# Four pre-LayerNorm graph layers over a dense adjacency matrix, per batch

A Trainium2 kernel in Tile, and a series of changes to it. Each change is traced through the code, then its result is given.

Each batch passes through four graph layers, and the outer loop steps two generators in turn: `layer0` of batch b and `rest` (layers 1 to 3) of batch b-1. DMAs on `nc.sync` bring `x` and eight row blocks of the adjacency matrix into SBUF; the tensor engine transposes the blocks and runs all matmuls into PSUM tiles of the tags `big` and `acc`, two slots each. ScalarE, VectorE and GpSimd normalise, mask, evacuate and combine, and the result `z` leaves by DMA. All tiles come from tagged slots of the pools `const`, `adjp`, `work`, `small` and `psum`. The semaphores between writers and readers, and the release of each slot, are derived from the accesses that the code makes to each tile.

## The inputs

The reference program's inputs, by name, type and shape:

~~~text
x: float32 [16, 1024, 128]
adj: float32 [16, 1024, 1024]
nodemask: bool [16, 1024]
L0_gnn_W0: float32 [128, 128]
L0_gnn_b0: float32 [128]
L0_gnn_W1: float32 [128, 128]
L0_gnn_b1: float32 [128]
L0_gnn_W2: float32 [128, 128]
L0_gnn_b2: float32 [128]
L1_gnn_W1: float32 [128, 256]
L1_gnn_b1: float32 [256]
L1_gnn_W2: float32 [256, 128]
L1_gnn_b2: float32 [128]
L1_gnn_eps: float32 [1]
L2_gnn_W: float32 [128, 128]
L2_gnn_a: float32 [256]
L3_gnn_W_w: float32 [128, 128]
L3_gnn_W_b: float32 [128]
L3_gnn_A: float32 [128, 128]
L3_gnn_ig_w: float32 [1, 256]
L3_gnn_ig_b: float32 [1]
L3_gnn_fg_w: float32 [1, 256]
L3_gnn_fg_b: float32 [1]
L3_gnn_og_w: float32 [1, 256]
L3_gnn_og_b: float32 [1]
~~~

## The kernel

This version passes the check below.

~~~python
from contextlib import ExitStack
import concourse.bass as bass
import concourse.tile as tile
from concourse import mybir
from concourse.masks import make_identity
from concourse._compat import with_exitstack
F32 = mybir.dt.float32
U8 = mybir.dt.uint8
AF = mybir.ActivationFunctionType
ALU = mybir.AluOpType
AX = mybir.AxisListType
P = 128
N = 1024
NB = N // P
D = 128
HALF = 512
LN_EPS = 1e-5
NORM_EPS = 1e-12
FLOOR = 1e-30
@with_exitstack
def tile_adj_preln(
    ctx: ExitStack,
    tc: tile.TileContext,
    x: bass.AP,
    adj: bass.AP,
    nodemask: bass.AP,
    L0_W0: bass.AP,
    L0_b0: bass.AP,
    L0_W1: bass.AP,
    L0_b1: bass.AP,
    L0_W2: bass.AP,
    L0_b2: bass.AP,
    L1_W1: bass.AP,
    L1_b1: bass.AP,
    L1_W2: bass.AP,
    L1_b2: bass.AP,
    L1_eps: bass.AP,
    L2_W: bass.AP,
    L2_a: bass.AP,
    L3_W_w: bass.AP,
    L3_W_b: bass.AP,
    L3_A: bass.AP,
    L3_ig_w: bass.AP,
    L3_ig_b: bass.AP,
    L3_fg_w: bass.AP,
    L3_fg_b: bass.AP,
    L3_og_w: bass.AP,
    L3_og_b: bass.AP,
    out: bass.AP,
):
    nc = tc.nc
    B = x.shape[0]
    H = L1_W1.shape[1]
    NH = H // P
    const = ctx.enter_context(tc.tile_pool(name="const", bufs=1))
    adjp = ctx.enter_context(tc.tile_pool(name="adjp", bufs=1))
    work = ctx.enter_context(tc.tile_pool(name="work", bufs=1))
    small = ctx.enter_context(tc.tile_pool(name="small", bufs=4))
    psum = ctx.enter_context(tc.tile_pool(name="psum", bufs=2, space=bass.MemoryType.PSUM))
    def load(b):
        a_in = []
        xt = work.tile([P, NB, D], F32, tag="x", name=f"x_{b}", bufs=3)
        nc.sync.dma_start(xt, x[b].rearrange("(c p) d -> p c d", p=P))
        for c in range(NB):
            t = adjp.tile([P, N], F32, tag="adjN", name=f"adjN_{b}_{c}", bufs=10)
            nc.sync.dma_start(t, adj[b, c * P : (c + 1) * P, :])
            a_in.append(t)
        return xt, a_in
    loaded = {0: load(0)}
    ident = const.tile([P, P], F32, name="ident")
    make_identity(nc, ident)
    ones = const.tile([P, 1], F32, name="ones")
    nc.vector.memset(ones, 1.0)
    half = const.tile([P, 1], F32, name="half")
    nc.vector.memset(half, 0.5)
    mhalf = const.tile([P, NB], F32, name="mhalf")
    nc.vector.memset(mhalf, -0.5)
    floor = const.tile([P, 1], F32, name="floor")
    nc.vector.memset(floor, FLOOR)
    def load_const(name, shape, src):
        t = const.tile(shape, F32, name=name)
        with nc.allow_non_contiguous_dma(reason="small parameters, once"):
            nc.scalar.dma_start(t, src)
        return t
    def row(name, src, n=D):
        return load_const(name, [P, n], src.partition_broadcast(P))
    w0 = [load_const(f"w0_{i}", [D, D], w) for i, w in enumerate((L0_W0, L0_W1, L0_W2))]
    b0 = [row(f"b0_{i}", v) for i, v in enumerate((L0_b0, L0_b1, L0_b2))]
    w11 = load_const("w11", [D, H], L1_W1)
    b11 = load_const("b11", [P, NH], L1_b1.rearrange("(c p) -> p c", p=P))
    w12 = load_const("w12", [P, NH, D], L1_W2.rearrange("(c p) d -> p c d", p=P))
    b12 = row("b12", L1_b2)
    eps1 = row("eps1", L1_eps, 1)
    w2 = load_const("w2", [D, D], L2_W)
    a1col = load_const("a1col", [D, 1], L2_a[0:D].rearrange("(p o) -> p o", o=1))
    a2row = row("a2row", L2_a[D : 2 * D])
    w3 = load_const("w3", [D, D], L3_W_w)
    wb3row = row("wb3row", L3_W_b)
    wb3col = load_const("wb3col", [D, 1], L3_W_b.rearrange("(p o) -> p o", o=1))
    am = load_const("am", [D, D], L3_A)
    gw = const.tile([P, 2, 3], F32, name="gw")
    gb = const.tile([P, 3], F32, name="gb")
    with nc.allow_non_contiguous_dma(reason="small parameters, once"):
        for g, (w, v) in enumerate(((L3_ig_w, L3_ig_b), (L3_fg_w, L3_fg_b), (L3_og_w, L3_og_b))):
            nc.scalar.dma_start(gw[:, :, g : g + 1], w.rearrange("o (c p) -> p c o", p=P))
            nc.scalar.dma_start(gb[:, g : g + 1], v.partition_broadcast(P))
    R = B * NB
    mask8 = const.tile([R, P], U8, name="mask8")
    nc.scalar.dma_start(mask8, nodemask.rearrange("b (c p) -> (b c) p", p=P))
    maskf = const.tile([R, P], F32, name="maskf")
    nc.vector.tensor_copy(maskf, mask8)
    maskT = const.tile([P, R], F32, name="maskT")
    def big(name):
        return psum.tile([P, N], F32, tag="big", name=name)
    def acc_tile(name):
        return psum.tile([P, N], F32, tag="acc", name=name)
    pm = big("pm")
    nc.tensor.transpose(pm[:, :R], maskf, ident[:R, :R])
    nc.vector.tensor_copy(maskT, pm[:, :R])
    eps1p = const.tile([P, 1], F32, name="eps1p")
    nc.vector.tensor_scalar_add(eps1p, eps1, 1.0)
    ident_e = const.tile([P, P], F32, name="ident_e")
    nc.vector.tensor_scalar_mul(ident_e, ident, eps1p)
    pw = big("pw")
    nc.tensor.transpose(pw[:, 0:D], w2, ident)
    nc.tensor.transpose(pw[:, D : 2 * D], w3, ident)
    nc.tensor.transpose(pw[:, 2 * D : 3 * D], am, ident)
    w2T = const.tile([D, D], F32, name="w2T")
    nc.vector.tensor_copy(w2T, pw[:, 0:D])
    w3T = const.tile([D, D], F32, name="w3T")
    nc.vector.tensor_copy(w3T, pw[:, D : 2 * D])
    asym = const.tile([D, D], F32, name="asym")
    nc.vector.tensor_add(asym, pw[:, 2 * D : 3 * D], am)
    a1bc = const.tile([D, P], F32, name="a1bc")
    nc.vector.tensor_copy(a1bc, a1col.to_broadcast([D, P]))
    pa = big("pa")
    nc.tensor.matmul(pa[:, 0:P], w2T, a1bc, start=True, stop=True)
    wa1 = const.tile([D, P], F32, name="wa1")
    nc.vector.tensor_copy(wa1, pa[:, 0:P])
    def wt(name, shape=(P, N)):
        return work.tile(list(shape), F32, tag="w4", name=name, bufs=11)
    def nodes(name):
        return wt(name, (P, NB, D))
    def chunk(name):
        return work.tile([P, N], F32, tag="chunk", name=name, bufs=5)
    def sm(name, shape):
        return small.tile(list(shape), F32, tag=name.split("_")[0], name=name)
    def flat(t):
        return t.rearrange("p c d -> p (c d)")
    def by_block(t):
        return t.rearrange("p (c d) -> p c d", d=D)
    def per_node(t):
        return t[:, :, None].to_broadcast([P, NB, D])
    def per_feature(t):
        return t[:, None, :].to_broadcast([P, NB, D])
    def power(dst, src):
        nc.gpsimd.tensor_tensor(dst, src, mhalf, op=ALU.pow)
    def to_features(k, src):
        ps = big(f"psT{k}")
        for c in range(NB):
            nc.tensor.transpose(ps[:, c * P : (c + 1) * P], src[:, c, :], ident)
        return ps
    def to_nodes(k, src):
        ps = big(f"psN{k}")
        for c in range(NB):
            nc.tensor.transpose(ps[:, c * P : (c + 1) * P], src[:, c * P : (c + 1) * P], ident)
        return by_block(ps)
    def project(k, srcT, w):
        ps = big(f"psP{k}")
        for c in range(NB):
            nc.tensor.matmul(
                ps[:, c * D : (c + 1) * D], srcT[:, c * P : (c + 1) * P], w, start=True, stop=True
            )
        return by_block(ps)
    def wide(ps, lhsT, rhs, start=True, stop=True):
        for s in range(0, N, HALF):
            r = rhs if rhs.shape[1] == HALF else rhs[:, s : s + HALF]
            nc.tensor.matmul(ps[:, s : s + HALF], lhsT, r, start=start, stop=stop)
    def layernorm_relu(k, xt):
        st = sm(f"st_{k}", [P, NB, 6])
        mv = sm(f"mv_{k}", [P, NB, 2])
        for c in range(NB):
            nc.vector.bn_stats(st[:, c, :], xt[:, c, :])
        for c in range(NB):
            nc.vector.bn_aggr(mv[:, c, :], st[:, c, :])
        ve = sm(f"ve_{k}", [P, NB])
        nc.vector.tensor_scalar_add(ve, mv[:, :, 1], LN_EPS)
        rstd = sm(f"rstd_{k}", [P, NB])
        power(rstd, ve)
        hn = work.tile([P, NB, D], F32, tag="hn", name=f"hn_{k}", bufs=2)
        for c in range(NB):
            nc.vector.tensor_scalar(
                hn[:, c, :], xt[:, c, :], mv[:, c, 0:1], rstd[:, c : c + 1],
                op0=ALU.subtract, op1=ALU.mult,
            )
        nc.scalar.activation(flat(hn), flat(hn), AF.Relu)
        return hn
    def pipelined(first, second, lag=1):
        made = {}
        for j in range(NB + lag):
            if j < NB:
                made[j] = first(j)
            if j >= lag:
                second(j - lag, made.pop(j - lag))
            yield
    def layer0(b, st):
        xt, a_in = loaded.pop(b)
        st["x"], st["adjN"] = xt, a_in
        hn = layernorm_relu(f"{b}_0", xt)
        yield
        ps = to_features(f"{b}_0", hn)
        hT = wt(f"hT_{b}_0")
        nc.scalar.copy(hT, ps)
        yield
        su = sm(f"su_{b}", [P, NB])
        aT = []
        for c in range(NB):
            pt = big(f"pt_{b}_{c}")
            for r in range(NB):
                nc.tensor.transpose(pt[:, r * P : (r + 1) * P], a_in[r][:, c * P : (c + 1) * P], ident)
            t = adjp.tile([P, N], F32, tag="adjT", name=f"adjT_{b}_{c}", bufs=16)
            nc.scalar.activation(t, pt, AF.Copy, accum_out=su[:, c : c + 1])
            aT.append(t)
            yield
        st["adjT"], st["su"] = aT, su
        for i in range(3):
            k = f"{b}_{i}"
            pp = project(k, hT, w0[i])
            h = nodes(f"h_{k}")
            nc.vector.tensor_add(h, pp, per_feature(b0[i]))
            sq = nodes(f"sq_{k}")
            nc.scalar.activation(flat(sq), flat(h), AF.Square)
            ss = sm(f"ss_{k}", [P, NB])
            nc.vector.reduce_sum(ss, sq, axis=AX.X)
            nc.vector.tensor_scalar_max(ss, ss, NORM_EPS * NORM_EPS)
            rn = sm(f"rn_{k}", [P, NB])
            power(rn, ss)
            nh = nodes(f"nh_{k}")
            nc.vector.tensor_mul(nh, h, per_node(rn))
            yield
            ps = to_features(f"n{k}", nh)
            nhT = wt(f"nhT_{k}")
            nc.scalar.copy(nhT, ps)
            yield
            acc = acc_tile(f"acc0_{k}")
            def cos(j):
                pc = big(f"pc_{k}_{j}")
                wide(pc, nhT[:, j * P : (j + 1) * P], nhT)
                ew = chunk(f"ew_{k}_{j}")
                nc.vector.tensor_mul(ew, pc, aT[j])
                return ew
            def gather(j, ew):
                wide(acc, h[:, j, :], ew, start=(j == 0), stop=(j == NB - 1))
            yield from pipelined(cos, gather, lag=2)
            hT = wt(f"hT_{b}_{i + 1}")
            nc.scalar.activation(hT, acc, AF.Relu if i < 2 else AF.Copy)
            yield
        po = to_nodes(f"{b}_0", hT)
        nc.vector.tensor_add(xt, po, xt)
        yield
    def layer1(b, st):
        xt, a_in = st["x"], st.pop("adjN")
        k = f"{b}_1"
        hn = layernorm_relu(k, xt)
        yield
        acc = acc_tile(f"acc1_{b}")
        for j in range(NB):
            wide(acc, hn[:, j, :], a_in[j], start=(j == 0), stop=False)
            yield
        for j in range(NB):
            nc.tensor.matmul(
                acc[:, j * P : (j + 1) * P], hn[:, j, :], ident_e, start=False, stop=(j % 4 == 3)
            )
        g = wt(f"g_{b}")
        nc.scalar.copy(g, acc)
        yield
        y1 = []
        for c in range(NH):
            py = big(f"py_{b}_{c}")
            wide(py, w11[:, c * P : (c + 1) * P], g)
            y = wt(f"y1_{b}_{c}")
            nc.scalar.activation(y, py, AF.Relu, bias=b11[:, c : c + 1])
            y1.append(y)
            yield
        py2 = big(f"py2_{b}")
        for j in range(NB):
            for c in range(NH):
                nc.tensor.matmul(
                    py2[:, j * D : (j + 1) * D], y1[c][:, j * P : (j + 1) * P], w12[:, c, :],
                    start=(c == 0), stop=(c == NH - 1),
                )
        y2 = nodes(f"y2_{b}")
        nc.vector.tensor_add(y2, by_block(py2), per_feature(b12))
        nc.vector.tensor_mul(y2, y2, per_node(maskT[:, b * NB : (b + 1) * NB]))
        nc.vector.tensor_add(xt, xt, y2)
        yield
    def layer2(b, st):
        xt, aT, su = st["x"], st["adjT"], st.pop("su")
        k = f"{b}_2"
        hn = layernorm_relu(k, xt)
        yield
        ps = to_features(k, hn)
        hnT = wt(f"hnT_{k}")
        nc.scalar.copy(hnT, ps)
        yield
        pp = project(k, hnT, w2)
        h = nodes(f"h_{k}")
        nc.vector.tensor_copy(h, pp)
        p1 = big(f"p1_{b}")
        wide(p1, wa1, hnT)
        s1 = wt(f"s1_{b}")
        nc.scalar.copy(s1, p1)
        ha = nodes(f"ha_{b}")
        nc.vector.tensor_mul(ha, h, per_feature(a2row))
        s2 = sm(f"s2_{b}", [P, NB])
        nc.vector.reduce_sum(s2, ha, axis=AX.X)
        hs = sm(f"hs_{b}", [P, D])
        nc.vector.reduce_sum(hs, h.rearrange("p c d -> p d c"), axis=AX.X)
        yield
        acc = acc_tile(f"acc2_{b}")
        ws = wt(f"ws_{b}")
        def weights(j):
            e = chunk(f"e2_{b}_{j}")
            nc.scalar.activation(e, s1, AF.Tanh, bias=s2[:, j : j + 1])
            nc.scalar.activation(e, e, AF.Exp)
            w = chunk(f"w2_{b}_{j}") if j else ws
            nc.vector.scalar_tensor_tensor(w, aT[j], 0.0, e, op0=ALU.is_gt, op1=ALU.mult)
            return w
        def gather(j, w):
            wide(acc, h[:, j, :], w, start=(j == 0), stop=False)
            if j:
                nc.gpsimd.tensor_add(ws, ws, w)
        yield from pipelined(weights, gather, lag=2)
        wide(acc, hs, floor.to_broadcast([P, HALF]), start=False, stop=True)
        nT = wt(f"nT_{b}")
        nc.scalar.copy(nT, acc)
        pd = big(f"pd_{b}")
        for j in range(NB):
            nc.tensor.matmul(pd[:, j : j + 1], ws[:, j * P : (j + 1) * P], ones, start=True, stop=True)
        yield
        alone = sm(f"alone_{b}", [P, NB])
        nc.vector.tensor_scalar(alone, su, 0.0, None, op0=ALU.is_equal)
        kept = nodes(f"kept_{b}")
        nc.gpsimd.tensor_mul(kept, hn, per_node(alone))
        den = sm(f"den_{b}", [P, NB])
        nc.vector.tensor_scalar_add(den, pd[:, 0:NB], FLOOR * N)
        rden = sm(f"rden_{b}", [P, NB])
        nc.vector.reciprocal(rden, den)
        nc.vector.tensor_scalar(alone, alone, -1.0, 1.0, op0=ALU.mult, op1=ALU.add)
        nc.vector.tensor_mul(rden, rden, alone)
        po = to_nodes(k, nT)
        o = nodes(f"o_{b}")
        nc.vector.tensor_mul(o, po, per_node(rden))
        nc.gpsimd.tensor_add(xt, xt, kept)
        nc.vector.tensor_add(xt, xt, o)
        yield
    def layer3(b, st):
        xt, aT = st["x"], st.pop("adjT")
        k = f"{b}_3"
        hn = layernorm_relu(k, xt)
        yield
        ps = to_features(k, hn)
        hnT = wt(f"hnT_{k}")
        nc.scalar.copy(hnT, ps)
        yield
        ph = big(f"ph_{b}")
        wide(ph, w3T, hnT)
        hT = wt(f"h3T_{b}")
        nc.scalar.activation(hT, ph, AF.Identity, bias=wb3col)
        pp = project(k, hnT, w3T)
        h = nodes(f"h_{k}")
        nc.vector.tensor_add(h, pp, per_feature(wb3row))
        yield
        pg = big(f"pg_{b}")
        wide(pg, asym, hT)
        gT = wt(f"gT_{b}")
        nc.scalar.copy(gT, pg)
        yield
        acc = acc_tile(f"acc3_{b}")
        def attend(j):
            pe = big(f"pe_{b}_{j}")
            wide(pe, gT[:, j * P : (j + 1) * P], hT)
            e = chunk(f"e3_{b}_{j}")
            nc.vector.scalar_tensor_tensor(e, aT[j], 0.0, pe, op0=ALU.is_gt, op1=ALU.mult)
            top = sm(f"top_{b}_{j}", [P, 1])
            nc.vector.tensor_reduce(top, e, axis=AX.X, op=ALU.max, negate=True)
            s = sm(f"sum_{b}_{j}", [P, 1])
            nc.scalar.activation(e, e, AF.Exp, bias=top, accum_out=s)
            w = chunk(f"w3_{b}_{j}")
            nc.gpsimd.tensor_mul(w, e, aT[j])
            rs = sm(f"rs_{b}_{j}", [P, 1])
            nc.vector.reciprocal(rs, s)
            hs = sm(f"hsc_{b}_{j}", [P, D])
            nc.vector.tensor_scalar_mul(hs, h[:, j, :], rs)
            return w, hs
        def gather(j, w_hs):
            wide(acc, w_hs[1], w_hs[0], start=(j == 0), stop=(j == NB - 1))
        yield from pipelined(attend, gather, lag=2)
        hpT = wt(f"hpT_{b}")
        nc.scalar.activation(hpT, acc, AF.Relu)
        yield
        pgt = big(f"pgt_{b}")
        for j in range(NB):
            for c, src in enumerate((hnT, hpT)):
                nc.tensor.matmul(
                    pgt[:, j * 3 : (j + 1) * 3], src[:, j * P : (j + 1) * P], gw[:, c, :],
                    start=(c == 0), stop=(c == 1),
                )
        gate = sm(f"gate_{b}", [P, NB, 3])
        nc.vector.tensor_add(
            gate, pgt[:, 0 : 3 * NB].rearrange("p (c g) -> p c g", g=3),
            gb[:, None, :].to_broadcast([P, NB, 3]),
        )
        nc.scalar.activation(gate, gate, AF.Tanh, scale=0.5)
        nc.vector.tensor_scalar(gate, gate, 0.5, 0.5, op0=ALU.mult, op1=ALU.add)
        pn = to_nodes(k, hpT)
        z = nodes(f"z_{b}")
        nc.vector.tensor_mul(z, pn, per_node(gate[:, :, 0]))
        zf = nodes(f"zf_{b}")
        nc.gpsimd.tensor_mul(zf, hn, per_node(gate[:, :, 1]))
        nc.vector.tensor_add(z, z, zf)
        nc.scalar.activation(flat(z), flat(z), AF.Tanh, scale=0.5)
        nc.scalar.activation(flat(z), flat(z), AF.Tanh, scale=0.5, bias=half)
        nc.vector.tensor_mul(z, z, per_node(gate[:, :, 2]))
        nc.vector.tensor_add(z, z, xt)
        nc.scalar.dma_start(out[b].rearrange("(c p) d -> p c d", p=P), z)
        yield
    def rest(b, st):
        yield from layer1(b, st)
        yield from layer2(b, st)
        yield from layer3(b, st)
    behind = iter(())
    for b in range(B + 1):
        ahead, state = iter(()), {}
        if b < B:
            if b + 1 < B:
                loaded[b + 1] = load(b + 1)
            ahead = layer0(b, state)
        going = [ahead, behind]
        while going:
            for g in list(going):
                if next(g, going) is going:
                    going.remove(g)
        behind = rest(b, state) if b < B else iter(())
_INS = [
    "x", "adj", "nodemask",
    "L0_gnn_W0", "L0_gnn_b0", "L0_gnn_W1", "L0_gnn_b1", "L0_gnn_W2", "L0_gnn_b2",
    "L1_gnn_W1", "L1_gnn_b1", "L1_gnn_W2", "L1_gnn_b2", "L1_gnn_eps",
    "L2_gnn_W", "L2_gnn_a",
    "L3_gnn_W_w", "L3_gnn_W_b", "L3_gnn_A",
    "L3_gnn_ig_w", "L3_gnn_ig_b", "L3_gnn_fg_w", "L3_gnn_fg_b", "L3_gnn_og_w", "L3_gnn_og_b",
]
def kernel(**inputs):
    import numpy as _np
    import concourse.bacc as _bacc
    import concourse.tile as _tile
    from concourse import mybir as _mybir
    from concourse.bass_utils import run_bass_kernel_spmd as _run
    nc = _bacc.Bacc("TRN2", target_bir_lowering=False, num_devices=1)
    arrays, args = {}, []
    for name in _INS:
        a = _np.ascontiguousarray(inputs[name])
        if a.dtype == _np.bool_:
            a = a.view(_np.uint8)
        arrays[f"in_{name}_dram"] = a
        args.append(nc.dram_tensor(f"in_{name}_dram", a.shape, _mybir.dt.from_np(a.dtype), kind="ExternalInput").ap())
    shape = tuple(inputs["x"].shape)
    args.append(nc.dram_tensor("out_0_dram", shape, _mybir.dt.float32, kind="ExternalOutput").ap())
    with _tile.TileContext(nc) as tc:
        tile_adj_preln(tc, *args)
    r = _run(nc, [arrays], core_ids=[0])
    return r.results[0]["out_0_dram"]
~~~

## The check

Each version is built for the chip and then run in the instruction-level simulator with its race detector on. The run must end, and the outputs must be finite and agree with the reference within bounds. A version can fail by a data race (a PSUM bank conflict among them), a semaphore race, a deadlock, NaN or inf, wrong values, a read of memory that it has not written, or a refusal by the build. The simulator fills memory that was never written with NaN and refuses most reads of bytes that still belong to an earlier tile. Tile gives a tile its slot at its first write; tiles of one tag take their slots in the order in which the code first writes them, while other ready work may be reordered; a deadlock over slots is found when the kernel is built.

## Change 1, to the kernel above

~~~diff
--- before.py
+++ after.py
@@ -229,7 +229,7 @@
             h = nodes(f"h_{k}")
             nc.vector.tensor_add(h, pp, per_feature(b0[i]))
             sq = nodes(f"sq_{k}")
-            nc.scalar.activation(flat(sq), flat(h), AF.Square)
+            nc.gpsimd.tensor_mul(sq, h, h)
             ss = sm(f"ss_{k}", [P, NB])
             nc.vector.reduce_sum(ss, sq, axis=AX.X)
             nc.vector.tensor_scalar_max(ss, ss, NORM_EPS * NORM_EPS)
@@ -251,7 +251,7 @@
                 return ew
             def gather(j, ew):
                 wide(acc, h[:, j, :], ew, start=(j == 0), stop=(j == NB - 1))
-            yield from pipelined(cos, gather, lag=2)
+            yield from pipelined(cos, gather)
             hT = wt(f"hT_{b}_{i + 1}")
             nc.scalar.activation(hT, acc, AF.Relu if i < 2 else AF.Copy)
             yield
@@ -291,7 +291,7 @@
                 )
         y2 = nodes(f"y2_{b}")
         nc.vector.tensor_add(y2, by_block(py2), per_feature(b12))
-        nc.vector.tensor_mul(y2, y2, per_node(maskT[:, b * NB : (b + 1) * NB]))
+        nc.gpsimd.tensor_mul(y2, y2, per_node(maskT[:, b * NB : (b + 1) * NB]))
         nc.vector.tensor_add(xt, xt, y2)
         yield
     def layer2(b, st):
@@ -311,7 +311,7 @@
         s1 = wt(f"s1_{b}")
         nc.scalar.copy(s1, p1)
         ha = nodes(f"ha_{b}")
-        nc.vector.tensor_mul(ha, h, per_feature(a2row))
+        nc.gpsimd.tensor_mul(ha, h, per_feature(a2row))
         s2 = sm(f"s2_{b}", [P, NB])
         nc.vector.reduce_sum(s2, ha, axis=AX.X)
         hs = sm(f"hs_{b}", [P, D])
@@ -421,22 +421,24 @@
         nc.vector.tensor_add(z, z, zf)
         nc.scalar.activation(flat(z), flat(z), AF.Tanh, scale=0.5)
         nc.scalar.activation(flat(z), flat(z), AF.Tanh, scale=0.5, bias=half)
-        nc.vector.tensor_mul(z, z, per_node(gate[:, :, 2]))
+        nc.gpsimd.tensor_mul(z, z, per_node(gate[:, :, 2]))
         nc.vector.tensor_add(z, z, xt)
         nc.scalar.dma_start(out[b].rearrange("(c p) d -> p c d", p=P), z)
         yield
     def rest(b, st):
         yield from layer1(b, st)
+        if b + 2 < B:
+            pass
         yield from layer2(b, st)
         yield from layer3(b, st)
     behind = iter(())
     for b in range(B + 1):
         ahead, state = iter(()), {}
         if b < B:
-            if b + 1 < B:
-                loaded[b + 1] = load(b + 1)
+            if b not in loaded:
+                loaded[b] = load(b)
             ahead = layer0(b, state)
-        going = [ahead, behind]
+        going = [behind, ahead]
         while going:
             for g in list(going):
                 if next(g, going) is going:
~~~

The change moves four elementwise operations to `nc.gpsimd`, shortens the lag in `layer0` to one, issues `load(b)` in its own iteration and steps `behind` before `ahead`. Two things are to be checked: whether the `adjN` tiles of `load(b)` get slots without a circular wait on `layer1`, and whether `w4`, `chunk` and `big` tiles, in their new first-write order, always find a slot that can be freed.

`adjN` has 10 slots and a batch fills 8. Tiles c = 0, 1 of batch b take the two slots that batch b-1 leaves; c = 2 to 7 need tile c-2 of batch b-1, last read by `wide(acc, hn[:, j, :], a_in[j], start=(j == 0), stop=False)` in `layer1`. The code reaches the first transposes of batch b after j = 1. Matmuls j = 2 to 5 write an `acc` tile that has its slot and read nothing of batch b, so they are ready and go before the waiting transposes.

In `w4`, `layer0` keeps at most two tiles live and `rest` four (`hnT`, `h3T`, `h`, `gT`; `layer1` keeps `NH`, at most 2 for the room that `w11` and `w12` have): six of 11. In `chunk`, `rest` peaks at two older `w`, one `e` and the new `w`, beside one waiting `ew`: five of 5. In `big`, only `pd` outlives a `yield` and `layer0` uses one at a time: two of 2. The moved multiplies touch SBUF tiles only.

Verdict: it passes the check.

Result: the version passed the check.

## Change 2, on top of change 1

~~~diff
--- before.py
+++ after.py
@@ -311,7 +311,7 @@
         s1 = wt(f"s1_{b}")
         nc.scalar.copy(s1, p1)
         ha = nodes(f"ha_{b}")
-        nc.gpsimd.tensor_mul(ha, h, per_feature(a2row))
+        nc.vector.tensor_mul(ha, h, per_feature(a2row))
         s2 = sm(f"s2_{b}", [P, NB])
         nc.vector.reduce_sum(s2, ha, axis=AX.X)
         hs = sm(f"hs_{b}", [P, D])
@@ -427,16 +427,14 @@
         yield
     def rest(b, st):
         yield from layer1(b, st)
-        if b + 2 < B:
-            pass
         yield from layer2(b, st)
         yield from layer3(b, st)
     behind = iter(())
     for b in range(B + 1):
         ahead, state = iter(()), {}
         if b < B:
-            if b not in loaded:
-                loaded[b] = load(b)
+            if b + 1 < B:
+                loaded[b + 1] = load(b + 1)
             ahead = layer0(b, state)
         going = [behind, ahead]
         while going:
~~~

The change returns the `ha` multiply to `nc.vector`, drops an empty branch in `rest` and issues `load(b + 1)` one iteration early, with `behind` still stepped before `ahead`. Two things are to be checked: whether the ten `adjN` slots serve the early loads without a circular wait on `layer0` and `layer1`, and whether the three `x` slots cover every batch whose `xt` is still in use.

With 10 `adjN` slots, tiles 0 and 1 of batch b+1 need tiles 6 and 7 of batch b-1, read last by `layer1` in trip b. Tiles 2 to 7 need tiles 0 to 5 of batch b, read by the transposes of `layer0` in trip b and by `wide(acc, hn[:, j, :], a_in[j], start=(j == 0), stop=False)` in trip b+1. None of these readers uses batch b+1. In trip b+1 the first transposes of that batch are coded after j = 1, but matmuls j = 2 to 5 fill an `acc` tile that has its slot, so they are ready and go first. Only loads use `nc.sync`, so in its queue a waiting load can hold back later loads alone.

In trip b, `rest` uses the `x` tile of batch b-1, `layer0` that of batch b, and the load fills that of batch b+1: three of 3 slots. The slot comes from batch b-2, whose last reader, `nc.vector.tensor_add(z, z, xt)`, stands in trip b-1. The output DMA reads `z`, not `xt`.

Verdict: it passes the check.

Result: the version passed the check.

## Change 3, on top of change 2

~~~diff
--- before.py
+++ after.py
@@ -75,7 +75,7 @@
     nc.vector.memset(half, 0.5)
     mhalf = const.tile([P, NB], F32, name="mhalf")
     nc.vector.memset(mhalf, -0.5)
-    floor = const.tile([P, 1], F32, name="floor")
+    floor = const.tile([P, HALF], F32, name="floor")
     nc.vector.memset(floor, FLOOR)
     def load_const(name, shape, src):
         t = const.tile(shape, F32, name=name)
@@ -311,7 +311,7 @@
         s1 = wt(f"s1_{b}")
         nc.scalar.copy(s1, p1)
         ha = nodes(f"ha_{b}")
-        nc.vector.tensor_mul(ha, h, per_feature(a2row))
+        nc.gpsimd.tensor_mul(ha, h, per_feature(a2row))
         s2 = sm(f"s2_{b}", [P, NB])
         nc.vector.reduce_sum(s2, ha, axis=AX.X)
         hs = sm(f"hs_{b}", [P, D])
~~~

The change widens `floor` from one column to `HALF` columns, leaving its use in `layer2` as written, and moves the `ha` multiply to `nc.gpsimd`. Two things are to be checked: whether all pools together still fit in each SBUF partition with the larger `floor`, and whether `floor.to_broadcast([P, HALF])` is a valid `HALF`-column operand when `floor` already has that shape.

`floor` grows from 4 bytes a partition, padded to 32, to 2048. Beside it `const` holds twenty tiles of 512 bytes (10240), ten small ones at 32 (320), `mask8` at 128, `w11` and `w12` at 8 x H, and `maskT` at 32 x B. With H at least 128 and B at least 1, `const` with `floor` included needs 13792 or more. `adjp` takes 26 tiles of 4096 (106496) and `work` 21 (86016). `small` keeps four buffers of 17 tags, 1760 x 4 = 7040. The Trainium skill's page "SBUF — State Buffer" gives 224 KiB less 16 KiB of scratch, 212992 bytes. After the first three pools at most 6688 remain, fewer than `small` needs. The 2016 added bytes are fewer than 7040, so the shortage falls on this last SBUF pool.

The broadcast asks for the shape that `floor` already has, and `rhs.shape[1] == HALF` makes `wide` take it whole. The `ha` operands all lie in SBUF. The kernel is refused because `small` has no room.

Verdict: the build refuses it.

Result: the version was refused by the build.

~~~text
ValueError: Not enough space for pool "small" with 6.875 kb per partition, max_allocated=0 in MemoryType.SB. There was 4.90625 kb per partition left
  Pool allocated at kernel.py:58
  line 470, in kernel: tile_adj_preln(tc, *args)
~~~

## Change 4, on top of change 2

~~~diff
--- before.py
+++ after.py
@@ -62,7 +62,7 @@
         xt = work.tile([P, NB, D], F32, tag="x", name=f"x_{b}", bufs=3)
         nc.sync.dma_start(xt, x[b].rearrange("(c p) d -> p c d", p=P))
         for c in range(NB):
-            t = adjp.tile([P, N], F32, tag="adjN", name=f"adjN_{b}_{c}", bufs=10)
+            t = adjp.tile([P, N], F32, tag="adjN", name=f"adjN_{b}_{c}", bufs=11)
             nc.sync.dma_start(t, adj[b, c * P : (c + 1) * P, :])
             a_in.append(t)
         return xt, a_in
@@ -311,7 +311,7 @@
         s1 = wt(f"s1_{b}")
         nc.scalar.copy(s1, p1)
         ha = nodes(f"ha_{b}")
-        nc.vector.tensor_mul(ha, h, per_feature(a2row))
+        nc.gpsimd.tensor_mul(ha, h, per_feature(a2row))
         s2 = sm(f"s2_{b}", [P, NB])
         nc.vector.reduce_sum(s2, ha, axis=AX.X)
         hs = sm(f"hs_{b}", [P, D])
~~~

The change raises the `adjN` buffers from ten to eleven and moves the `ha` multiply in `layer2` from `nc.vector` to `nc.gpsimd`. Two things are to be checked: whether all pools together still fit in each SBUF partition with the additional `adjN` slot, and whether the `ha` multiply has only SBUF operands and is complete before `reduce_sum` reads `ha`.

One more `adjN` slot is one more tile of 1024 fp32 values, 4096 bytes a partition, so `adjp` holds 11 + 16 tiles, 110592 bytes. `const` holds twenty tiles of 512 (10240), eleven padded to 32 (352), `mask8` at 128, `w11` and `w12` at 8 x H, and `maskT` at 32 x B: at least 11776 with H at least 128. `work` holds 3 + 11 + 5 + 2 tiles, 86016. `small` has 17 tags, 1760 bytes together, times four: 7040. A partition offers 224 KiB less 16 KiB of descriptor scratch, about 212,800 bytes. The first three pools leave at most about 4,400, which is less than 7040. Since 4096 is below 7040, the growth eats only into the share of `small`, opened last of the SBUF pools.

`ha`, `h` and `a2row` are tiles of `work` and `const`, so GpSimd can reach them. `nc.vector.reduce_sum(s2, ha, axis=AX.X)` reads what the multiply writes, and that dependency puts a semaphore between the two engines. The place that breaks is the allocation of `small`.

Verdict: the build refuses it.

Result: the version was refused by the build.

~~~text
ValueError: Not enough space for pool "small" with 6.875 kb per partition, max_allocated=0 in MemoryType.SB. There was 2.875 kb per partition left
  Pool allocated at kernel.py:58
  line 470, in kernel: tile_adj_preln(tc, *args)
~~~

## Change 5, on top of change 1

~~~diff
--- before.py
+++ after.py
@@ -75,7 +75,7 @@
     nc.vector.memset(half, 0.5)
     mhalf = const.tile([P, NB], F32, name="mhalf")
     nc.vector.memset(mhalf, -0.5)
-    floor = const.tile([P, 1], F32, name="floor")
+    floor = const.tile([P, HALF], F32, name="floor")
     nc.vector.memset(floor, FLOOR)
     def load_const(name, shape, src):
         t = const.tile(shape, F32, name=name)
@@ -331,7 +331,7 @@
             if j:
                 nc.gpsimd.tensor_add(ws, ws, w)
         yield from pipelined(weights, gather, lag=2)
-        wide(acc, hs, floor.to_broadcast([P, HALF]), start=False, stop=True)
+        wide(acc, hs, floor, start=False, stop=True)
         nT = wt(f"nT_{b}")
         nc.scalar.copy(nT, acc)
         pd = big(f"pd_{b}")
@@ -421,7 +421,7 @@
         nc.vector.tensor_add(z, z, zf)
         nc.scalar.activation(flat(z), flat(z), AF.Tanh, scale=0.5)
         nc.scalar.activation(flat(z), flat(z), AF.Tanh, scale=0.5, bias=half)
-        nc.gpsimd.tensor_mul(z, z, per_node(gate[:, :, 2]))
+        nc.vector.tensor_mul(z, z, per_node(gate[:, :, 2]))
         nc.vector.tensor_add(z, z, xt)
         nc.scalar.dma_start(out[b].rearrange("(c p) d -> p c d", p=P), z)
         yield
~~~

The change stores `floor` at `HALF` columns, passes it to `wide` without a broadcast, and moves the last gate multiply on `z` from `nc.gpsimd` to `nc.vector`. Two things are to be checked: whether all pools together still fit in each SBUF partition with the larger `floor`, and whether `wide` uses all of `floor` for both halves of `acc`.

`floor` changes from one column, padded to 32 bytes a partition, to 512 columns, 2048 bytes. The rest of `const` is twenty tiles of 512 (10240), ten padded to 32 (320), `mask8` at 128, `w11` and `w12` at 8 x H, and `maskT` at 32 x B. As `NH = H // P` is at least 1, `const` needs at least 13792. `adjp` has 10 + 16 tiles of 4096, 106496 bytes, and `work` 21, 86016. Usable SBUF is 224 KiB less the 16 KiB scratch, about 212,800 a partition, so at most about 6,500 remain for `small`. Its 17 tags sum to 1760 bytes, and `bufs=4` makes 7040. The added 2016 is below 7040, so the first three pools keep their room and `small` does not.

In `wide`, `rhs.shape[1] == HALF` holds, so both values of `s` multiply by all 512 columns of `floor`, each into one bank of `acc`. The gate multiply on `nc.vector` has SBUF operands. The operands are right, but `small` cannot be placed.

Verdict: the build refuses it.

Result: the version was refused by the build.

~~~text
ValueError: Not enough space for pool "small" with 6.875 kb per partition, max_allocated=0 in MemoryType.SB. There was 4.90625 kb per partition left
  Pool allocated at kernel.py:58
  line 472, in kernel: tile_adj_preln(tc, *args)
~~~

## Change 6, on top of change 2

~~~diff
--- before.py
+++ after.py
@@ -62,7 +62,7 @@
         xt = work.tile([P, NB, D], F32, tag="x", name=f"x_{b}", bufs=3)
         nc.sync.dma_start(xt, x[b].rearrange("(c p) d -> p c d", p=P))
         for c in range(NB):
-            t = adjp.tile([P, N], F32, tag="adjN", name=f"adjN_{b}_{c}", bufs=10)
+            t = adjp.tile([P, N], F32, tag="adjN", name=f"adjN_{b}_{c}", bufs=11)
             nc.sync.dma_start(t, adj[b, c * P : (c + 1) * P, :])
             a_in.append(t)
         return xt, a_in
@@ -75,7 +75,7 @@
     nc.vector.memset(half, 0.5)
     mhalf = const.tile([P, NB], F32, name="mhalf")
     nc.vector.memset(mhalf, -0.5)
-    floor = const.tile([P, 1], F32, name="floor")
+    floor = const.tile([P, HALF], F32, name="floor")
     nc.vector.memset(floor, FLOOR)
     def load_const(name, shape, src):
         t = const.tile(shape, F32, name=name)
@@ -142,7 +142,7 @@
     def nodes(name):
         return wt(name, (P, NB, D))
     def chunk(name):
-        return work.tile([P, N], F32, tag="chunk", name=name, bufs=5)
+        return work.tile([P, N], F32, tag="chunk", name=name, bufs=6)
     def sm(name, shape):
         return small.tile(list(shape), F32, tag=name.split("_")[0], name=name)
     def flat(t):
@@ -311,7 +311,7 @@
         s1 = wt(f"s1_{b}")
         nc.scalar.copy(s1, p1)
         ha = nodes(f"ha_{b}")
-        nc.vector.tensor_mul(ha, h, per_feature(a2row))
+        nc.gpsimd.tensor_mul(ha, h, per_feature(a2row))
         s2 = sm(f"s2_{b}", [P, NB])
         nc.vector.reduce_sum(s2, ha, axis=AX.X)
         hs = sm(f"hs_{b}", [P, D])
@@ -331,7 +331,7 @@
             if j:
                 nc.gpsimd.tensor_add(ws, ws, w)
         yield from pipelined(weights, gather, lag=2)
-        wide(acc, hs, floor.to_broadcast([P, HALF]), start=False, stop=True)
+        wide(acc, hs, floor, start=False, stop=True)
         nT = wt(f"nT_{b}")
         nc.scalar.copy(nT, acc)
         pd = big(f"pd_{b}")
@@ -423,7 +423,7 @@
         nc.scalar.activation(flat(z), flat(z), AF.Tanh, scale=0.5, bias=half)
         nc.gpsimd.tensor_mul(z, z, per_node(gate[:, :, 2]))
         nc.vector.tensor_add(z, z, xt)
-        nc.scalar.dma_start(out[b].rearrange("(c p) d -> p c d", p=P), z)
+        nc.sync.dma_start(out[b].rearrange("(c p) d -> p c d", p=P), z)
         yield
     def rest(b, st):
         yield from layer1(b, st)
~~~

The change adds an `adjN` and a `chunk` buffer, stores `floor` at `HALF` columns for direct use, moves the `ha` multiply to `nc.gpsimd` and issues the output DMA from `nc.sync`. Two things are to be checked: whether all pools together still fit in each SBUF partition, and whether the output DMA, behind the `load(b + 1)` transfers on `nc.sync`, releases `z` without a circular wait.

`chunk` at six buffers makes `work` 3 + 11 + 6 + 2 = 22 tiles of 4096, 90112 bytes a partition. `adjp` has 11 + 16 tiles, 110592. `const` carries `floor` at 2048, twenty tiles of 512 (10240), ten padded to 32 (320), `mask8` at 128, 8 x H for `w11` and `w12`, and 32 x B for `maskT`; with H at least 128 and B at least 1 it needs 13792 or more. A partition has 224 KiB less 16 KiB of descriptor scratch, about 212,800. After `const` and `adjp` at most about 88,400 are left, about 1,700 short of `work`. `small` is opened after `work`, so it is not reached.

In trip b, `load(b + 1)` is coded ahead of the output of batch b-1. With 11 slots its last five `adjN` tiles wait for `layer1` of batch b, j = 0 to 4. Even if `z` kept one of 11 `w4` slots until those reads, `layer0` needs two at once, so they never wait for `z`. The refusal comes from the size of `work`.

Verdict: the build refuses it.

Result: the version was refused by the build.

~~~text
ValueError: Not enough space for pool "work" with 88 kb per partition, max_allocated=0 in MemoryType.SB. There was 84.90625 kb per partition left
  Pool allocated at kernel.py:57
  line 470, in kernel: tile_adj_preln(tc, *args)
~~~
